# A change to a kernel

A Trainium2 kernel in raw Bass. Each change is traced through the code before it is run; then its result is given, and at the end why.

## The inputs

From the reference program:

~~~python
kernel_name = 'mk_gnn_preln_d4_gnn_r8_56a604'
~~~

The reference program's inputs, by name, type and shape:

~~~text
x: float32 [384, 512]
src: int32 [12672]
dst: int32 [12672]
edge_attr_128: float32 [12672, 128]
edge_type_2: int32 [12672]
L0_gnn_Wq: float32 [512, 512]
L0_gnn_Wk: float32 [512, 512]
L0_gnn_Wv: float32 [512, 512]
L0_gnn_bq: float32 [512]
L0_gnn_bk: float32 [512]
L0_gnn_bv: float32 [512]
L1_gnn_basis1: float32 [30, 512, 512]
L1_gnn_att1: float32 [2, 30]
L1_gnn_gate_w1: float32 [2, 512, 1]
L1_gnn_root1: float32 [512, 512]
L1_gnn_bias1: float32 [512]
L1_gnn_basis2: float32 [30, 512, 512]
L1_gnn_att2: float32 [2, 30]
L1_gnn_gate_w2: float32 [2, 512, 1]
L1_gnn_root2: float32 [512, 512]
L1_gnn_bias2: float32 [512]
L2_gnn_W1: float32 [512, 1024]
L2_gnn_att_src1: float32 [8, 128]
L2_gnn_att_dst1: float32 [8, 128]
L2_gnn_b1: float32 [1024]
L2_gnn_W2: float32 [1024, 512]
L2_gnn_att_src2: float32 [8, 64]
L2_gnn_att_dst2: float32 [8, 64]
L2_gnn_b2: float32 [512]
L3_gnn_W1: float32 [512, 640]
L3_gnn_b1: float32 [512]
L3_gnn_W2: float32 [512, 512]
L3_gnn_b2: float32 [512]
L3_gnn_W_ih: float32 [1536, 512]
L3_gnn_W_hh: float32 [1536, 512]
L3_gnn_b_ih: float32 [1536]
L3_gnn_b_hh: float32 [1536]
L3_gnn_gamma: float32 [512]
L3_gnn_beta: float32 [512]
L3_gnn_run_mean: float32 [512]
L3_gnn_run_var: float32 [512]
~~~

## The kernel

This version passes the check below. Parts that the changes do not touch are left out, as marked.

~~~python
from contextlib import ExitStack
import concourse.bass as bass
import concourse.mybir as mybir
from concourse.alu_op_type import AluOpType as ALU
ACT = mybir.ActivationFunctionType
AX_X = mybir.AxisListType.X
F32 = mybir.dt.float32
F32R = mybir.dt.float32r
BF16 = mybir.dt.bfloat16
F16 = mybir.dt.float16
I32 = mybir.dt.int32
P = 128
N = 384
NT = N // P
F = 512
FC = F // P
E = 12672
ET = E // P
ED = 128
HEADS = 8
D0 = F // HEADS
BASES = 30
REL = 2
LN_EPS = 1e-5
BN_EPS = 1e-5
SLOPE = 0.2
FAR = -1e30
C1, C2 = 128, 64
ROWS = 4
KP = BASES * ROWS
HALF = F // 2
SLOT = 2048
PM = SLOT // F
PB = HALF // ROWS // PM
TB = PB // 4
PS, DS = 3, 4
DB = BASES // 2
EB = 3
SR, VR = 6, 8
NB = 6
BW = N // NB
SLACK = 400
KEY = 1024
LB = 9
WIN = 96
STEP = 32
PAD = 16
LAG = 3
LC = 3
def blocks_of(t):
    per = E // NB
    return [m for m in range(NB) if P * t - SLACK < per * (m + 1) and P * (t + 1) + SLACK > per * m]
VISITS = [(t, m) for t in range(ET) for m in blocks_of(t)]
FIRST = [min(v for v, (t, b) in enumerate(VISITS) if b == m) for m in range(NB)]
LAST = [max(v for v, (t, b) in enumerate(VISITS) if b == m) for m in range(NB)]
PLAIN = [sum(1 for u in range(v + 1) if u not in LAST) for v in range(len(VISITS))]
UPTO = [max(v for v, (u, b) in enumerate(VISITS) if u == t) + 1 for t in range(ET)]
def build(nc, a, out):
    with ExitStack() as ctx:
        def sb(name, shape, dt=F32):
            return ctx.enter_context(nc.sbuf_tensor(name, shape, dt))
        def sem(name):
            return ctx.enter_context(nc.semaphore(name))
        ps = ctx.enter_context(nc.psum_tensor("ps", [P, 8, 512], F32))
        mixm = sb("mixm", [P, 26624])
        ring_d = mixm[:, 0:DS * SLOT].rearrange("p (k n) -> p k n", k=DS)
        ring_p = mixm[:, DS * SLOT:(DS + PS) * SLOT].rearrange("p (k n) -> p k n", k=PS)
        w_mix = [mixm[:, o:o + 4096] for o in (14336, 22528)]
        def w_rows(l, r, c):
            return w_mix[l][:, (r * FC + c) * F:(r * FC + c + 1) * F]
        node = sb("node", [P, 10752])
        roots = node[:, 0:4096].rearrange("p (l c n) -> p l c n", l=2, c=FC)
        wvm = node[:, 4096:5888].rearrange("p (c n) -> p c n", c=FC)
        wqkv = node[:, 5888:6656].rearrange("p (c n) -> p c n", c=FC)
        attT = node[:, 6656:7808].rearrange("p (t n) -> p t n", t=NT)
        qT = node[0:D0, 7808:8192]
# ... lines 77 to 97 left out
        mixc = sb("mixc", [P, 2, BASES, REL])
        spread = sb("spread", [P, 2, 192])
        gw = sb("gw", [P, 2, FC, REL])
        bqk = sb("bqk", [D0, 2])
        stats = sb("stats", [P, NT, 6])
        mv = sb("mv", [P, NT, 2])
# ... lines 104 to 113 left out
        gate = sb("gate", [P, NT, REL])
        ga_w = [mixm[:, 18432:22528].rearrange("p (c n) -> p c n", c=FC),
                mixm[:, 0:4096].rearrange("p (c n) -> p c n", c=2 * FC)]
        ga_wT = [mixm[:, 14336:18432].rearrange("p (j n) -> p j n", j=HEADS),
                 mixm[:, 4096:8192].rearrange("p (j n) -> p j n", j=FC)]
        ga_b = mixm[:, 8192:9728]
        C = [C1, C2]
# ... lines 121 to 163 left out
        with nc.sbuf_tensor("early", [P, 1472], F32) as early:
# ... lines 165 to 172 left out
        with nc.sbuf_tensor("mats", [P, 4, NT, N], F32) as mats:
# ... lines 174 to 179 left out
        nodes_dram = nc.dram_tensor("nodes_scratch", (N, F), F32, kind="Internal").ap()
        ld_x, ld_edge, ld_l0, ld_mixc, ld_l1 = (sem(f"ld_{n}") for n in ("x", "edge", "l0", "mixc", "l1"))
        ld_wvm, ld_row0 = sem("ld_wvm"), sem("ld_row0")
        ld_sp = sem("ld_sp")
        ld_p = [sem(f"ld_p{k}") for k in range(PS)]
        ld_d = [sem(f"ld_d{k}") for k in range(DS)]
        out_sem = sem("out_sem")
# ... lines 187 to 229 left out
        p_used = sem("p_used")
        w_cp = sem("w_cp")
        sp_ok = sem("sp_ok")
        x2_ok = sem("x2_ok")
        ld_ga = [sem("ld_ga0"), sem("ld_ga1")]
        ld_gaT = [sem("ld_gaT0"), sem("ld_gaT1")]
        ld_gaa = sem("ld_gaa")
# ... lines 237 to 294 left out
        gn_v = sem("gn_v")
        gn_s = sem("gn_s")
        out_ok = sem("out_ok")
        bank = [ps[:, b, :] for b in range(8)]
        def bank3(b, w):
            return bank[b][:, 0:NT * w].rearrange("p (t n) -> p t n", t=NT)
        def cols(t):
            return slice(t * P, (t + 1) * P)
        YB = [5, 0, 4, 5, 0, 4, 5, 0]
        OB = [1, 2, 3]
        def hx_banks(g):
            return ([0, 1, 2], 1) if g else ([0, 1, 2, 3, 6, 7], 2)
        mean = node[:, 5888:5888 + F - D0]
        grz = tmp[:, 0:4, :].rearrange("p (b a) n -> p b (a n)", b=2)
        gn = tmp[:, 4:6, :]
        gd = tmp[:, 6:8, :]
        GB = [1, 2, 3, 1, 2, 3, 1, 2, 3]
        block = ctx.enter_context(nc.Block())
        @block.sync
        def _(sp):
            sp.dma_start(edge_i[:], a["edge"]).then_inc(ld_edge, 16)
            sp.dma_start(x[:], a["x"]).then_inc(ld_x, 16)
            sp.dma_start(wqkv, a["wqkv"]).then_inc(ld_l0, 16)
            sp.dma_start(bqk[:], a["bqk"]).then_inc(ld_l0, 16)
            sp.dma_start(spread[0:KP], a["spread"]).then_inc(ld_sp, 16)
            def load_p(b):
                if b >= PS:
                    sp.wait_ge(p_used, b - PS + 1)
                sp.dma_start(ring_p[0:KP, b % PS, :], a["basis_p"][b]).then_inc(ld_p[b % PS], 16)
            load_p(0)
            sp.dma_start(wvm, a["wvm"]).then_inc(ld_wvm, 16)
            for b in range(1, PS):
                load_p(b)
            sp.dma_start(ga_a[0][:], a["ga_a1"]).then_inc(ld_gaa, 16)
            sp.wait_ge(set_ok, 1)
            for e in range(2):
                sp.dma_start(ga_a[1][e * C2:(e + 1) * C2, e], a["ga_a2"][:, e]).then_inc(ld_gaa, 16)
            sp.dma_start(gw[:], a["gw"]).then_inc(ld_l1, 16)
            sp.dma_start(rows[:, 1:3], a["rows"][1:3].partition_broadcast(P)).then_inc(ld_l1, 16)
            for b in range(PS, 8):
                load_p(b)
            sp.dma_start(roots, a["roots"]).then_inc(ld_l1, 16)
            for b in range(8, 24):
                load_p(b)
            sp.dma_start(ga_w[0], a["ga_w1"]).then_inc(ld_ga[0], 16)
            sp.wait_ge(rg_mm, NT)
            sp.dma_start(ga_wT[0], a["ga_w1T"]).then_inc(ld_gaT[0], 16)
            for b in range(24, 2 * PB):
                load_p(b)
            sp.dma_start(w1b[:], a["w1b"]).then_inc(ld_l3, 16)
            sp.dma_start(bn[:], a["bn"]).then_inc(ld_l3, 16)
            sp.wait_ge(p_used, 2 * PB)
            sp.dma_start(ga_b, a["ga_b"].partition_broadcast(P)).then_inc(ld_gab, 16)
            sp.dma_start(b1, a["b1"].partition_broadcast(P)).then_inc(ld_l3, 16)
            sp.wait_ge(mix_done, 4 * BASES)
            sp.dma_start(ga_wT[1], a["ga_w2T"]).then_inc(ld_gaT[1], 16)
            sp.dma_start(ga_w[1], a["ga_w2"]).then_inc(ld_ga[1], 16)
            sp.wait_ge(rg_mm, 2 * NT)
            sp.dma_start(w1a, a["w1a"]).then_inc(ld_l3, 16)
            sp.wait_ge(x2_ok, NT)
            sp.dma_start(b_hh, a["b_hh"].partition_broadcast(P)).then_inc(ld_l3, 16)
            sp.wait_ge(hx_mm, 2 * NT)
            sp.dma_start(w_hh, a["w_hh"]).then_inc(ld_l3, 16)
            sp.dma_start(w_ih, a["w_ih"]).then_inc(ld_ih, 16)
            sp.dma_start(w2, a["w2"]).then_inc(ld_ih, 16)
            sp.wait_ge(pv_used, 2 * HEADS)
            sp.dma_start(b_ih, a["b_ih"].partition_broadcast(P)).then_inc(ld_b3, 16)
            sp.wait_ge(ls_sum, 1)
            def edges(i, first):
                for m in range(LB // LC):
                    if not first:
                        sp.wait_ge(sum_ok, i * LB + (LC * m - LB + LC))
                    at = bass.ds(i * (LB // LC) + m, 1)
                    sp.dma_start(ea[:, m:m + 1, :], a["edge_attr"][:, at, :]).then_inc(ld_ea[m], 16)
                    sp.dma_start(idx[:, m:m + 1, :], a["src_idx"][:, at, :]).then_inc(ld_ea[m], 16)
# ... lines 370 to 379 left out
        def _(pool):
            nc.gpsimd.iota(iota32[:], [[1, N]], base=0, channel_multiplier=0,
                           allow_small_or_imprecise_dtypes=True)
            nc.gpsimd.iota(keys, [[KEY, 2], [1, N]], base=0, channel_multiplier=0,
                           allow_small_or_imprecise_dtypes=True)
            for f, end in ((lo_f, 0), (hi_f, 1)):
                t = 0
                while t < ET:
                    edge = min(blocks_of(t)) if end == 0 else max(blocks_of(t)) + 1
                    u = t
                    while u < ET and edge == (min(blocks_of(u)) if end == 0 else max(blocks_of(u)) + 1):
                        u += 1
                    nc.gpsimd.memset(f[:, t:u], float(BW * edge))
                    t = u
            nc.gpsimd.iota(start_f[:], [[STEP, ET // LB], [0, LB]], base=-PAD, channel_multiplier=0,
                           allow_small_or_imprecise_dtypes=True)
            nc.gpsimd.iota(pidx[:], [[0, 1]], base=0, channel_multiplier=1,
                           allow_small_or_imprecise_dtypes=True).then_inc(consts, 1)
            def load_d(k):
                if k >= DS:
                    pool.wait_ge(mix_done, 4 * (k - DS) + 4)
                pool.dma_start(ring_d[:, k % DS, :], a["basis_d"][k]).then_inc(ld_d[k % DS], 16)
            pool.wait_ge(ld_x, 16)
            pool.dma_start(rows[:, 0], a["rows"][0].partition_broadcast(P)).then_inc(ld_row0, 16)
            pool.dma_start(mixc[:], a["mixc"].partition_broadcast(P)).then_inc(ld_mixc, 16)
            pool.wait_ge(ld_l0, 32)
            for k in range(2 * DB):
                load_d(k)
            for n in range(2 * HEADS):
                pool.wait_ge(exg_ok, n + 1)
                hd = n % HEADS
                nc.gpsimd.tensor_tensor(ex[:, hd % 3], ex[:, hd % 3], cnt, ALU.mult).then_inc(pg_ok, 1)
            nc.gpsimd.memset(pool_mark[:], 0.0).then_inc(marks, 1)
            pool.wait_ge(pn_st, 16)
            def mark(n):
                pool.wait_ge(marks, n)
                nc.gpsimd.tensor_tensor(pool_mark[:], pool_mark[:], pool_mark[:], ALU.add).then_inc(marks, 1)
            def gathers(i, first):
                n = 1 if first else i * (LB + LB // LC) + (1 - LB)
                for q in range(LB):
                    if q % LC == 0:
                        pool.wait_ge(ld_ea[q // LC], i * 32 + 32)
                        mark(n)
                        n = n + 1
                    if not first:
                        pool.wait_ge(lo_ok, i * LB + (q - LB + 1))
                        mark(n)
                        n = n + 1
                    nc.gpsimd.indirect_dma_start(
                        out=got[:, q, :], out_offset=None, in_=nodes_dram,
                        in_offset=bass.IndirectOffsetOnAxis(ap=idx[:, q // LC, q % LC:q % LC + 1], axis=0)
                    ).then_inc(ld_got[q], 16)
            gathers(0, True)
            with pool.Fori(1, ET // LB) as i:
                gathers(i, False)
        @block.scalar
        def _(act):
            def ln_act(s, before=None):
                act.wait_ge(ln_var, s + 1)
                nc.scalar.activation(lnv[:], ve[:], ACT.Ln).then_inc(s_step, 1)
                act.wait_ge(s_step, (s if before is None else before) + 1)
                nc.scalar.activation(y0[:], lnv[:], ACT.Exp, scale=-0.5).then_inc(ln_y, 1)
                act.wait_ge(ln_scale, s + 1)
                for t in range(NT):
                    nc.scalar.activation(h[:, t, :], x[:, t, :], ACT.Relu, bias=nbias[:, t:t + 1],
                                         scale=rstd[:, t:t + 1]).then_inc(h_ok, 1)
            def hT_act(s):
                for c in (1, 3):
                    act.wait_ge(hT_mm, FC * s + c + 1)
                    nc.scalar.copy(hT[:, c, :], bank[c][:, 0:N]).then_inc(hT_s, 1)
            def rows_out(n):
                act.wait_ge(p_used, TB * (n + 1))
                l, q = divmod(n, HALF // 64)
                for r in range(REL):
                    to = w_rows(l, r, q // 2)[64 * (q % 2):64 * (q % 2) + 64, :]
                    nc.scalar.copy(to, bank[6 + n % 2][64 * r:64 * r + 64, :]).then_inc(w_cp, 1)
            def relational_act(l):
                act.wait_ge(gate_mm, l + 1)
                nc.scalar.activation(gate[:], bank3(4, REL), ACT.Sigmoid).then_inc(gate_ok, 1)
                for g in range(REL * FC):
                    act.wait_ge(yT_mm, REL * FC * l + g + 1)
                    nc.scalar.copy(yT[:, g, :], bank[YB[g]][:, 0:N]).then_inc(yT_ok, 1)
            ln_act(0)
            hT_act(0)
            act.wait_ge(ld_l0, 32)
            for n, (t_, b) in enumerate(((qT, 0), (kT, 1))):
                act.wait_ge(l0_mm, n + 1)
                nc.scalar.activation(t_, bank[b][0:D0, 0:N], ACT.Identity,
                                     bias=bqk[:, n:n + 1]).then_inc(qk_ok, 1)
            act.wait_ge(l0_mm, 4)
            nc.scalar.activation(mean, bank[3][:, 0:F - D0], ACT.Identity, scale=1.0 / N).then_inc(mean_ok, 1)
            def block_out(m):
                act.wait_ge(blk_mm, m + 1)
                half = slice(BW * (m % 2), BW * (m % 2) + BW)
                for e, cT in enumerate((c1T, c0T)):
                    nc.scalar.copy(cT[half, m // 2, :], bank[4 + m % 2][BW * e:BW * (e + 1), 0:N]).then_inc(blk_cp, 1)
            rows_out(0)
            block_out(0)
            block_out(1)
            rows_out(1)
            block_out(2)
            block_out(3)
            block_out(4)
            rows_out(2)
            block_out(5)
            for t in range(NT):
                act.wait_ge(cnt_mm, t + 1)
                nc.scalar.copy(cnt[:, t, :], bank[t][:, 0:N]).then_inc(cnt_ok, 1)
            for t in range(NT):
                act.wait_ge(sc_ok, t + 1)
                nc.scalar.activation(att[:, t, :], att[:, t, :], ACT.Exp, bias=smax[:, t:t + 1],
                                     scale=float(D0) ** -0.5, accum_out=ssum[:, t:t + 1]).then_inc(ex_ok, 1)
            act.wait_ge(deg_mm, 1)
            nc.scalar.copy(deg_row[:], bank[5][:, 0:N]).then_inc(deg_ok, 1)
            ln_act(1)
            rows_out(3)
            hT_act(1)
            relational_act(0)
            rows_out(4)
            rows_out(5)
            hT_act(2)
            rows_out(6)
            relational_act(1)
            rows_out(7)
            act.wait_ge(set_ok, 1)
            for g in range(2):
                act.wait_ge(wa_mm, g + 1)
                kc = FC * (g + 1)
                v = bank[4 + g][:, 0:kc * 16].rearrange("p (c e n) -> p c e n", c=kc, e=2)
                for e in range(2):
                    ins = nc.scalar.copy(wa[g][:, :, 32 * e:32 * e + 8], v[:, :, e, :])
                ins.then_inc(wa_ok, 1)
            def attention_act(g):
                nh = C[g]
                act.wait_ge(aT_mm, g + 1)
                nc.scalar.copy(aT, bank[4][0:40, 0:N]).then_inc(aT_ok, 1)
                nc.scalar.copy(aT_hi[:], bank[4][0:HEADS, 0:N]).then_inc(aT_ok, 1)
                banks, per = hx_banks(g)
                for n, b in enumerate(banks):
                    t, part = divmod(n, per)
                    act.wait_ge(hx_mm, (2 * NT if g else 0) + n + 1)
# ... lines 521 to 558 left out
            def window_out(i):
                act.wait_ge(scat, i * LB + LB)
                if not (isinstance(i, int) and i == 0):
                    act.wait_ge(z_used, i)
                nc.scalar.copy(zs, bank[7][0:WIN, :]).then_inc(z_ok, 1)
            def upper(i, first, width):
                for q in range(LB):
                    if width == WIN and q == 2 and not first:
                        window_out(i - 1)
                    act.wait_ge(sum_ok, i * LB + (q + 1))
                    if not (first and q < 3):
                        act.wait_ge(scat, i * LB + (q - 2))
                    nc.scalar.activation(m_hi[:, q % 3, :], got[:, q, :], ACT.Relu).then_inc(hi_ok, 1)
            def all_upper(width):
                upper(0, True, width)
                upper(1, False, width)
                with act.Fori(2, ET // LB) as i:
                    upper(i, False, width)
                if width == WIN:
                    window_out(ET // LB - 1)
# ... lines 579 to 589 left out
        def _(dve):
            steps = [0]
            def link(ins):
                steps[0] += 1
                ins.then_inc(v_step, 1)
                dve.wait_ge(v_step, steps[0])
            def ln_vec(s, fill=()):
                for t in range(NT):
                    ins = nc.vector.bn_stats(stats[:, t, :], x[:, t, :])
                link(ins)
                for t in range(NT):
                    ins = nc.vector.bn_aggr(mv[:, t, :], stats[:, t, :])
                link(ins)
                nc.vector.tensor_scalar(ve[:], mv[:, :, 1], LN_EPS, None, ALU.add).then_inc(ln_var, 1)
                for u in fill:
                    mix(u)
                dve.wait_ge(ln_y, s + 1)
                link(nc.vector.tensor_tensor(y1[:], y0[:], y0[:], ALU.mult))
                link(nc.vector.tensor_tensor(y1[:], y1[:], ve[:], ALU.mult))
                link(nc.vector.tensor_scalar(y1[:], y1[:], -0.5, 1.5, ALU.mult, ALU.add))
                link(nc.vector.tensor_tensor(rstd[:], y0[:], y1[:], ALU.mult))
                nc.vector.scalar_tensor_tensor(out=nbias[:], in0=mv[:, :, 0], scalar=-1.0, in1=rstd[:],
                                               op0=ALU.mult, op1=ALU.mult).then_inc(ln_scale, 1)
            def hT_vec(s):
                for c in (0, 2):
                    dve.wait_ge(hT_mm, FC * s + c + 1)
                    nc.vector.tensor_copy(hT[:, c, :], bank[c][:, 0:N]).then_inc(hT_v, 1)
            flat = mixc[:].rearrange("p l b r -> p (l b) r")
            def mix(u):
                layer, b = divmod(u, BASES)
                k = u // 2
                dve.wait_ge(ld_d[k % DS], 16 * (k // DS + 1))
                basis = ring_d[:, k % DS, (u % 2) * REL * F:(u % 2 + 1) * REL * F]
                for r in range(REL):
                    acc = w_mix[layer][:, (r * FC + 2) * F:(r * FC + 4) * F]
                    scale = flat[:, u:u + 1, r]
                    if b == 0:
                        nc.vector.tensor_scalar(acc, basis, scale, None, ALU.mult).then_inc(mix_done, 1)
                    else:
                        dve.wait_ge(mix_done, 2 * u + r - 1)
                        nc.vector.scalar_tensor_tensor(out=acc, in0=basis, scalar=scale, in1=acc,
                                                       op0=ALU.mult, op1=ALU.add).then_inc(mix_done, 1)
            def gated(l):
                dve.wait_ge(gate_ok, l + 1)
                for r in range(REL):
                    for t in range(NT):
                        nc.vector.tensor_scalar(gx[:, r, t, :], h[:, t, :], gate[:, t, r:r + 1], None,
                                                ALU.mult).then_inc(gx_ok, 1)
# ... lines 638 to 668 left out
            dve.wait_ge(ld_x, 16)
            ln_vec(0)
            dve.wait_ge(out_mm, 1)
            nc.vector.tensor_copy(outside_i[:], bank[5][:, 511:512]).then_inc(out_set, 1)
# ... lines 673 to 676 left out
            def make_s(k, at):
                nc.vector.tensor_scalar(oh_s[:, k, :], keys[:, 0, :], src_f[:, at], None, ALU.is_equal)
            def make_d(k, m, at):
                nc.vector.tensor_scalar(oh_d[:, k], keys[:, :, BW * m:BW * (m + 1)], v_f[:, at], None,
                                        ALU.is_equal).then_inc(oh_ok, 1)
            def visited(v):
                if v in LAST:
                    dve.wait_ge(blk_mm, LAST.index(v) + 1)
                else:
                    dve.wait_ge(oh_used, PLAIN[v])
            dve.wait_ge(out_set, 1)
            strays = dve.value_load(outside_i[0:1, 0:1])
            with dve.If(strays > 0):
                for m in range(NB):
                    for q in range(EB):
                        if m:
                            dve.wait_ge(oh_used, m * ET + q - EB + 1)
                        make_s(q, slice(q, q + 1))
                        make_d(q, m, slice(q, q + 1))
                    with dve.Fori(1, ET // EB) as i:
                        for q in range(EB):
                            dve.wait_ge(oh_used, i * EB + (m * ET + q - EB + 1))
                            make_s(q, bass.ds(i * EB + q, 1))
                            make_d(q, m, bass.ds(i * EB + q, 1))
            with dve.Else():
                for v, (t, m) in enumerate(VISITS):
                    if m == blocks_of(t)[0]:
                        if t >= SR:
                            visited(UPTO[t - SR] - 1)
                        make_s(t % SR, slice(t, t + 1))
                    if v >= VR:
                        visited(v - VR)
                    make_d(v % VR, m, slice(t, t + 1))
            def both_types(k):
                dve.wait_ge(blk_cp, 4 * (k + 1))
                nc.vector.tensor_tensor(cntT[:, k, :], c0T[:, k, :], c1T[:, k, :], ALU.add).then_inc(cntT_ok, 1)
            both_types(0)
            both_types(1)
            dve.wait_ge(ld_row0, 16)
            dve.wait_ge(l0_mm, 3)
            for t in range(NT):
                ins = nc.vector.tensor_tensor(v7[:, t, :], bank3(2, D0)[:, t, :], rows[:, 0, F - D0:F], ALU.add)
            ins.then_inc(v_ok, 1)
            both_types(2)
            for t in range(NT):
                dve.wait_ge(cnt_ok, t + 1)
                dve.wait_ge(sc_mm, t + 1)
                link(nc.vector.scalar_tensor_tensor(out=att[:, t, :], in0=cnt[:, t, :], scalar=0.5,
                                                    in1=bank[3 + t][:, 0:N], op0=ALU.is_gt, op1=ALU.mult))
                link(nc.vector.reduce_max(smax[:, t:t + 1], att[:, t, :], AX_X))
                nc.vector.tensor_scalar(smax[:, t:t + 1], smax[:, t:t + 1], -float(D0) ** -0.5, None,
                                        ALU.mult).then_inc(sc_ok, 1)
            dve.wait_ge(mean_ok, 1)
            link(nc.vector.tensor_tensor(mean, mean, rows[:, 0, 0:F - D0], ALU.add))
            for t in range(NT):
                nc.vector.tensor_tensor(x[:, t, 0:F - D0], x[:, t, 0:F - D0], mean, ALU.add)
            for j in range(NT):
                dve.wait_ge(attT_mm, j + 1)
                nc.vector.tensor_copy(attT[:, j, :], bank[j][:, 0:N]).then_inc(attT_ok, 1)
            dve.wait_ge(ex_ok, NT)
            link(nc.vector.reciprocal(srec[:], ssum[:]))
            dve.wait_ge(ld_mixc, 16)
            mix(0)
            dve.wait_ge(o7_mm, 1)
            for t in range(NT):
                ins = nc.vector.scalar_tensor_tensor(out=x[:, t, F - D0:F], in0=bank3(4, D0)[:, t, :],
                                                     scalar=srec[:, t:t + 1], in1=x[:, t, F - D0:F],
                                                     op0=ALU.mult, op1=ALU.add)
            link(ins)
            ln_vec(1, (1,))
            mix(2)
            hT_vec(1)
            mix(3)
            gated(0)
            dve.wait_ge(ld_l1, 48)
            for t in range(NT):
                nc.vector.tensor_tensor(x[:, t, :], x[:, t, :], rows[:, 2, :], ALU.add)
            for u in range(4, 34):
                mix(u)
            for t in range(NT):
                dve.wait_ge(rg_mm, t + 1)
                link(nc.vector.tensor_tensor(h[:, t, :], bank[OB[t]], rows[:, 1, :], ALU.add))
                nc.vector.tensor_scalar(h[:, t, :], h[:, t, :], 0.0, None, ALU.max).then_inc(h2_ok, 1)
            mix(34)
            hT_vec(2)
            mix(35)
            gated(1)
            for u in range(36, 60):
                mix(u)
            dve.wait_ge(yT_mm, 2 * REL * FC)
            for t in range(NT):
                nc.vector.tensor_tensor(cnt[:, t, cols(t)], cnt[:, t, cols(t)], ident[:], ALU.add)
                ins = nc.vector.tensor_tensor(cntT[:, t, cols(t)], cntT[:, t, cols(t)], ident[:], ALU.add)
            link(ins)
            nc.vector.tensor_scalar(far, cntT, 0.5, FAR, ALU.is_lt, ALU.mult)
            nc.vector.memset(hx[0][:, :, :, C1], 1.0)
            for t in range(NT):
                dve.wait_ge(rg_mm, NT + t + 1)
                nc.vector.tensor_tensor(x[:, t, :], x[:, t, :], bank[OB[t]], ALU.add).then_inc(x2_ok, 1)
            dve.wait_ge(x2_ok, NT)
            ln_vec(2)
            hT_vec(3)
            def attention_vec(g):
# ... lines 780 to 855 left out
            link(ins)
            ln_vec(3)
            hT_vec(4)
            dve.wait_ge(bn_y, 1)
# ... lines 860 to 887 left out
            def lower(i, q):
                dve.wait_ge(hi_ok, i * LB + (q + 1))
                nc.vector.scalar_tensor_tensor(out=m_lo[:, q % 3, :], in0=got[:, q % LB, :], scalar=0.0,
                                               in1=m_hi[:, q % 3, :].bitcast(F32), op0=ALU.max,
                                               op1=ALU.subtract).then_inc(lo_ok, 1)
            def messages(i, first, width):
                d = dstw_f if width == WIN else dst_f
                for q in range(LB):
                    dve.wait_ge(ld_got[q], i * 16 + 16)
                    dve.wait_ge(pre_mm, i * LB + (q + 1))
                    nc.vector.tensor_tensor(got[:, q, :], got[:, q, :], bank[4 + q % 3], ALU.add).then_inc(sum_ok, 1)
                    if not (first and q < 3):
                        dve.wait_ge(scat, i * LB + (q - 2))
                    nc.vector.tensor_scalar(oh_r[:, q % 3, 0:width], iota32[:, 0:width],
                                            d[:, bass.ds(i * LB + q, 1)], None, ALU.is_equal)
                    if not (first and q < 1):
                        lower(i, q - 1)
            def all_messages(width):
                messages(0, True, width)
                with dve.Fori(1, ET // LB) as i:
                    messages(i, False, width)
# ... lines 909 to 939 left out
        def _(pe):
            def chain(o, pairs, first=True, last=True):
                for n, (l, r) in enumerate(pairs):
                    ins = nc.tensor.matmul(o, l, r, start=first and n == 0, stop=last and n == len(pairs) - 1)
                return ins
            def transpose_h():
                for c in range(FC):
                    for t in range(NT):
                        ins = nc.tensor.transpose(bank[c][:, cols(t)], h[:, t, cols(c)], ident[:])
                    ins.then_inc(hT_mm, 1)
            def attention_vectors(g):
                pe.wait_ge(ld_gaT[g], 16)
                if g == 0:
                    pe.wait_ge(ld_gaa, 48)
                    v = bank[4][:, 0:FC * 16].rearrange("p (c e n) -> p c e n", c=FC, e=2)
                    for c in range(FC):
                        for hd in range(HEADS):
                            ins = nc.tensor.matmul(v[:, c, :, hd], ga_wT[0][:, hd, cols(c)], ga_a[0][:, hd, :],
                                                   start=True, stop=True)
                else:
                    v = bank[5][:, 0:2 * FC * 16].rearrange("p (c e n) -> p c e n", c=2 * FC, e=2)
                    for c in range(2 * FC):
                        for j in range(FC):
                            ins = nc.tensor.matmul(v[:, c, :, 2 * j:2 * j + 2].rearrange("p s e -> p e s"),
                                                   ga_wT[1][:, j, cols(c)], ga_a[1][:, :, j, :],
                                                   start=True, stop=True)
                ins.then_inc(wa_mm, 1)
            def mix_rows(b):
                n = b // TB
                if b == 0:
                    pe.wait_ge(ld_sp, 16)
                if b % TB == 0 and n >= 2:
                    pe.wait_ge(w_cp, REL * (n - 1))
                pe.wait_ge(ld_p[b % PS], 16 * (b // PS + 1))
                for m in range(PM):
                    j = b % TB * PM + m
                    ins = nc.tensor.matmul(bank[6 + n % 2],
                                           spread[0:KP, b // PB, 60 - ROWS * j:188 - ROWS * j],
                                           ring_p[0:KP, b % PS, m * F:(m + 1) * F], start=j == 0, stop=j == 15)
                ins.then_inc(p_used, 1)
            def relational(l, fill):
                pe.wait_ge(hT_v, 2 * (l + 2))
                pe.wait_ge(hT_s, 2 * (l + 2))
                pe.wait_ge(ld_l1, 48)
                for t in range(NT):
                    ins = chain(bank3(4, REL)[:, t, :], [(hT[:, c, cols(t)], gw[:, l, c, :]) for c in range(FC)])
                ins.then_inc(gate_mm, 1)
                for t in range(NT):
                    chain(bank[OB[t]], [(hT[:, c, cols(t)], roots[:, l, c, :]) for c in range(FC)], last=False)
                pe.wait_ge(gx_ok, REL * NT * (l + 1))
                if l == 0:
                    pe.wait_ge(deg_ok, 1)
                for g in range(REL * FC):
                    r, c = divmod(g, FC)
                    cT = (c0T, c1T)[r]
                    if g >= 3:
                        pe.wait_ge(yT_ok, REL * FC * l + g - 2)
                    chain(bank[YB[g]][:, 0:N], [(gx[:, r, j, cols(c)], cT[:, j, :]) for j in range(NT)]
                          ).then_inc(yT_mm, 1)
                for b in fill:
                    mix_rows(b)
                pe.wait_ge(yT_ok, REL * FC * (l + 1))
                if l == 1:
                    attention_vectors(0)
                def products(c, last=False):
                    for t in range(NT):
                        ins = chain(bank[OB[t]], [(yT[:, r * FC + c, cols(t)], w_rows(l, r, c)) for r in range(REL)],
                                    first=False, last=last)
                        if last:
                            ins.then_inc(rg_mm, 1)
                for c in range(2):
                    pe.wait_ge(w_cp, REL * (4 * l + 2 * c + 2))
                    products(c)
                pe.wait_ge(mix_done, 2 * BASES * (l + 1))
                products(2)
                products(3, True)
            pe.wait_ge(ident_ok, 1)
            pe.wait_ge(out_cnt, 1)
            nc.tensor.matmul(bank[5][:, 511:512], ones[:], outside[:], start=True, stop=True).then_inc(out_mm, 1)
            pe.wait_ge(h_ok, NT)
            transpose_h()
            pe.wait_ge(hT_v, 2)
            pe.wait_ge(hT_s, 2)
            pe.wait_ge(ld_l0, 32)
            for n in range(2):
                chain(bank[n][0:D0, 0:N], [(wqkv[:, c, D0 * n:D0 * (n + 1)], hT[:, c, :]) for c in range(FC)]
                      ).then_inc(l0_mm, 1)
            for t in range(NT):
                ins = chain(bank3(2, D0)[:, t, :], [(hT[:, c, cols(t)], wqkv[:, c, 2 * D0:3 * D0])
                                                    for c in range(FC)])
            ins.then_inc(l0_mm, 1)
            mix_rows(0)
            pe.wait_ge(hsum_ok, 1)
            pe.wait_ge(ld_wvm, 16)
            chain(bank[3][:, 0:F - D0], [(hsum[:, c:c + 1].to_broadcast([P, P]), wvm[:, c, :])
                                         for c in range(FC)]).then_inc(l0_mm, 1)
            def zeros(banks, first):
                for b in banks:
                    ins = nc.tensor.matmul(bank[b], zero[:, 0:1].to_broadcast([P, P]),
                                           zero[:, 0:1].to_broadcast([P, 512]), start=first, stop=not first)
                return ins
            def count(s, k, m, first, last):
                for_s, for_d = oh_s[:, s, :], oh_d[:, k].rearrange("p e n -> p (e n)")
                return nc.tensor.matmul(bank[4 + m % 2][:, 0:N], for_d, for_s, start=first, stop=last)
            pe.wait_ge(out_set, 1)
            strays = pe.value_load(outside_i[0:1, 0:1])
            with pe.If(strays > 0):
                early_rows = {0: range(1, 4), 2: range(4, 8), 5: range(8, 12)}
                for m in range(NB):
                    for b in early_rows.get(m, ()):
                        mix_rows(b)
                    if m >= 2:
                        pe.wait_ge(blk_cp, 2 * (m - 1))
                    zeros([4 + m % 2], True)
                    with pe.Fori(0, ET // EB) as i:
                        for q in range(EB):
                            pe.wait_ge(oh_ok, i * EB + (m * ET + q + 1))
                            count(q, q, m, False, False).then_inc(oh_used, 1)
                    zeros([4 + m % 2], False).then_inc(blk_mm, 1)
            with pe.Else():
                mix_rows(1)
                mix_rows(2)
                for v, (t, m) in enumerate(VISITS):
                    if v == FIRST[m] and m >= 2:
                        pe.wait_ge(blk_cp, 2 * (m - 1))
                    pe.wait_ge(oh_ok, v + 1)
                    ins = count(t % SR, v % VR, m, v == FIRST[m], v == LAST[m])
                    ins.then_inc(blk_mm if v == LAST[m] else oh_used, 1)
                    if v + 1 == UPTO[t] and t % 10 == 9:
                        mix_rows(3 + t // 10)
            pe.wait_ge(qk_ok, 2)
            pe.wait_ge(mean_ok, 1)
            pe.wait_ge(v_ok, 1)
            for k in range(NT):
                pe.wait_ge(cntT_ok, k + 1)
                for t in range(NT):
                    ins = nc.tensor.transpose(bank[t][:, cols(k)], cntT[:, k, cols(t)], ident[:])
                    if k == NT - 1:
                        ins.then_inc(cnt_mm, 1)
                pe.wait_ge(blk_cp, (4, 10, 12)[k])
                nc.tensor.matmul(bank[3 + k][:, 0:N], qT[:, cols(k)], kT, start=True, stop=True).then_inc(sc_mm, 1)
            mix_rows(12)
            pe.wait_ge(cnt_ok, NT)
            pe.wait_ge(ex_ok, NT)
            for j in range(NT):
                for t in range(NT):
                    ins = nc.tensor.transpose(bank[j][:, cols(t)], att[:, t, cols(j)], ident[:])
                ins.then_inc(attT_mm, 1)
            mix_rows(13)
            pe.wait_ge(attT_ok, NT)
            for t in range(NT):
                ins = chain(bank3(4, D0)[:, t, :], [(attT[:, j, cols(t)], v7[:, j, :]) for j in range(NT)])
            ins.then_inc(o7_mm, 1)
            chain(bank[5][:, 0:N], [(ones[:], cnt[:, t, :]) for t in range(NT)]).then_inc(deg_mm, 1)
            for b in (14, 15, 16):
                mix_rows(b)
            pe.wait_ge(h_ok, 2 * NT)
            transpose_h()
            mix_rows(17)
            relational(0, range(18, 24))
            mix_rows(24)
            mix_rows(25)
            pe.wait_ge(h2_ok, NT)
            transpose_h()
            mix_rows(26)
            mix_rows(27)
            relational(1, range(28, 32))
            attention_vectors(1)
            def attention(g):
                nh, kc, inT = C[g], FC * (g + 1), (oT if g else hT)
                done = g * HEADS
                pe.wait_ge(wa_ok, 2)
                chain(bank[4][0:40, 0:N], [(wa[g][:, c, :], inT[:, c, :]) for c in range(kc)]).then_inc(aT_mm, 1)
                pe.wait_ge(aT_ok, 2 * g + 1)
                for t in range(NT):
                    ins = nc.tensor.transpose(bank3(5, 40)[:, t, :], aT[:, cols(t)], ident[0:40, 0:40])
                ins.then_inc(ac_mm, 1)
                pe.wait_ge(ld_ga[g], 16)
                banks, per = hx_banks(g)
                pe.wait_ge(aT_ok, 2 * g + 2)
                pe.wait_ge(aT_lo_ok, g + 1)
                steps = [(n, c) for n in range(len(banks)) for c in range(kc)]
                share = -(-len(steps) // HEADS)
                for hd in range(HEADS):
                    if hd == 1:
                        pe.wait_ge(ac_ok, g + 1)
                    if hd >= 2:
                        pe.wait_ge(far_ok, done + hd - 1)
                    chain(bank[4 + hd % 2][:, 0:N], [(pick[0:HEADS, hd:hd + 1].to_broadcast([HEADS, P]), s_)
                                                     for s_ in (aT_hi[:], aT_lo[:])]).then_inc(as_mm, 1)
                    for n, c in steps[hd * share:(hd + 1) * share]:
                        t, part = divmod(n, per)
                        ins = nc.tensor.matmul(bank[banks[n]], inT[:, c, cols(t)],
                                               ga_w[g][:, c, part * F:(part + 1) * F], start=c == 0, stop=c == kc - 1)
                        if c == kc - 1:
                            ins.then_inc(hx_mm, 1)
                pe.wait_ge(rc_ok, g + 1)
                for t in range(NT):
                    ins = nc.tensor.transpose(bank[4][0:64, cols(t)],
                                              rcols[:, t].rearrange("p e n -> p (e n)").bitcast(F32), ident[:])
                ins.then_inc(rT_mm, 1)
                pe.wait_ge(rT_ok, g + 1)
                pe.wait_ge(hx_ok, 2 * NT + g * NT)
                def row_terms(hd):
                    n = done + hd
                    if hd >= 2:
                        pe.wait_ge(lr_ok, n - 1)
                    for e in range(2):
                        both = slice(32 * e, 32 * e + 2 * HEADS)
                        nc.tensor.matmul(bank[4 + 2 * e + hd % 2][:, 0:N],
                                         pick[both, hd:hd + 1].to_broadcast([2 * HEADS, P]),
                                         rT[both, :], start=True, stop=True).then_inc(rb_mm, 1)
                row_terms(0)
                row_terms(1)
                for hd in range(HEADS):
                    n = done + hd
                    if hd + 2 < HEADS:
                        row_terms(hd + 2)
                    pe.wait_ge(pg_ok, n + 1)
                    if n >= 2:
                        pe.wait_ge(pv_used, n - 1)
                    o = bank3(hd % 2, nh + 1)
                    for j in range(NT):
                        ins = chain(o[:, j, :], [(ex[:, hd % 3, t, cols(j)], hx[g][:, t, hd, :])
                                                 for t in range(NT)])
                    ins.then_inc(pv_mm, 1)
# ... lines 1166 to 1200 left out
            def edge_part(i, q, first):
                if q % LC == 0:
                    pe.wait_ge(ld_ea[q // LC], i * 32 + 32)
                if not (first and q < 3):
                    pe.wait_ge(sum_ok, i * LB + (q - 2))
                nc.tensor.matmul(bank[4 + q % 3], ea[:, q // LC, cols(q % LC)], w1b[:], start=True, stop=True
                                 ).then_inc(pre_mm, 1)
            def scatter_all(i, q):
                pe.wait_ge(lo_ok, i * LB + (q + 1))
                for c in range(FC):
                    for m in (m_hi, m_lo):
                        ins = nc.tensor.matmul(bank[c][:, PAD:PAD + N], m[:, q % 3, cols(c)], oh_r[:, q % 3, :],
                                               start=False, stop=False)
                ins.then_inc(scat, 1)
            def scatter(i, q):
                if q == 0 and not (isinstance(i, int) and i == 0):
                    pe.wait_ge(z_ok, i)
                pe.wait_ge(lo_ok, i * LB + (q + 1))
                for m in (m_hi, m_lo):
                    ins = nc.tensor.matmul(bank[7][0:WIN, :], oh_r[:, q % 3, 0:WIN], m[:, q % 3, :],
                                           start=m is m_hi and q == 0, stop=m is m_lo and q % LB == LB - 1)
                ins.then_inc(scat, 1)
            def sums_all():
# ... lines 1224 to 1233 left out
            def sums_windows():
                def add_window(i):
                    pe.wait_ge(z_ok, i + 1)
                    for c in range(FC):
                        ins = nc.tensor.matmul(bank[c][:, bass.ds(i * STEP, WIN)], zs[:, cols(c)],
                                               ident[0:WIN, 0:WIN], start=False, stop=False)
                    ins.then_inc(z_used, 1)
                def turn(i, first):
                    for q in range(LB):
                        edge_part(i, q, first)
                        if not (first and q < LAG):
                            scatter(i, q - LAG)
                        if q == 4 and not first:
                            add_window(i - 1)
                turn(0, True)
# ... lines 1249 to 1265 left out
            for t in range(NT):
                for e in range(3):
                    if t == 2 and e == 2:
                        pe.wait_ge(gs_v, 1)
                    chain(bank[(3 + 3 * t + e) % 8], [(mT[:, c, cols(t)], w_ih[:, c, e * F:(e + 1) * F])
                                                      for c in range(FC)]).then_inc(gi_mm, 1)
def kernel(**inputs):
# ... lines 1273 to 1275 left out
    def get(name):
        return np.asarray(inputs[name])
    def chunks(w):
        return w.reshape(-1, P, w.shape[1]).transpose(1, 0, 2)
    def by_rows(basis):
        return basis.reshape(BASES, PB, PM, ROWS, F).transpose(1, 3, 0, 2, 4).reshape(PB, KP, SLOT)
    def by_pairs(basis):
        return basis.reshape(DB, 2, 2, P, F).transpose(0, 3, 1, 2, 4).reshape(DB, P, SLOT)
    basis = [get("L1_gnn_basis1"), get("L1_gnn_basis2")]
    spread = np.zeros((ROWS, BASES, 2, 3, 64), np.float32)
    for l in range(2):
        for i in range(ROWS):
            spread[i, :, l, 0:REL, 60 + i] = get(f"L1_gnn_att{l + 1}").T
    spread = spread.reshape(KP, 2, 192)
    lay = {
        "x": chunks(get("x")),
        "edge": np.stack([get(n).reshape(ET, P).T for n in ("src", "dst", "edge_type_2")], axis=1),
        "wqkv": chunks(np.concatenate([get(f"L0_gnn_W{n}")[:, F - D0:] for n in "qkv"], axis=1)),
        "bqk": np.stack([get("L0_gnn_bq")[F - D0:], get("L0_gnn_bk")[F - D0:]], axis=1),
        "wvm": chunks(get("L0_gnn_Wv")[:, :F - D0]),
        "rows": np.stack([get("L0_gnn_bv"), get("L1_gnn_bias1"), get("L1_gnn_bias2")]),
        "mixc": np.stack([get("L1_gnn_att1").T, get("L1_gnn_att2").T]),
        "gw": np.stack([get(f"L1_gnn_gate_w{l}")[:, :, 0].reshape(REL, FC, P).transpose(2, 1, 0) for l in (1, 2)], axis=1),
        "roots": np.stack([chunks(get("L1_gnn_root1")), chunks(get("L1_gnn_root2"))], axis=1),
        "spread": spread,
        "basis_p": np.concatenate([by_rows(b[:, :HALF]) for b in basis]),
        "basis_d": np.concatenate([by_pairs(b[:, HALF:]) for b in basis]),
        "ga_w1": chunks(get("L2_gnn_W1")),
        "ga_w1T": chunks(get("L2_gnn_W1").T),
        "ga_w2": chunks(get("L2_gnn_W2")),
# ... lines 1306 to 1323 left out
    for name, v in lay.items():
        v = np.ascontiguousarray(v)
        arrays[f"{name}_dram"] = v
        aps[name] = nc.dram_tensor(f"{name}_dram", v.shape, mybir.dt.from_np(v.dtype), kind="ExternalInput").ap()
    out = nc.dram_tensor("out_dram", (N, F), F32, kind="ExternalOutput").ap()
# ... lines 1329 to 1332 left out
~~~

## The check

Each version is built for the chip and then run in the instruction-level simulator with its race detector on. The run must end, and the outputs must be finite and agree with the reference within bounds. A version can fail by a data race, a semaphore race, a deadlock, NaN or inf, wrong values, a read of memory that it has not written, or a refusal by the build. The simulator fills memory that was never written with NaN and refuses most reads of bytes that still belong to an earlier tile.

## Change 1, to the kernel above

~~~diff
--- before.py
+++ after.py
@@ -314,17 +314,17 @@
         def _(sp):
             sp.dma_start(edge_i[:], a["edge"]).then_inc(ld_edge, 16)
             sp.dma_start(x[:], a["x"]).then_inc(ld_x, 16)
-            sp.dma_start(wqkv, a["wqkv"]).then_inc(ld_l0, 16)
-            sp.dma_start(bqk[:], a["bqk"]).then_inc(ld_l0, 16)
-            sp.dma_start(spread[0:KP], a["spread"]).then_inc(ld_sp, 16)
             def load_p(b):
                 if b >= PS:
                     sp.wait_ge(p_used, b - PS + 1)
                 sp.dma_start(ring_p[0:KP, b % PS, :], a["basis_p"][b]).then_inc(ld_p[b % PS], 16)
+            sp.dma_start(spread[0:KP], a["spread"]).then_inc(ld_sp, 16)
             load_p(0)
+            sp.dma_start(wqkv, a["wqkv"]).then_inc(ld_l0, 16)
+            sp.dma_start(bqk[:], a["bqk"]).then_inc(ld_l0, 16)
+            load_p(1)
             sp.dma_start(wvm, a["wvm"]).then_inc(ld_wvm, 16)
-            for b in range(1, PS):
-                load_p(b)
+            load_p(2)
             sp.dma_start(ga_a[0][:], a["ga_a1"]).then_inc(ld_gaa, 16)
             sp.wait_ge(set_ok, 1)
             for e in range(2):
@@ -334,12 +334,12 @@
             for b in range(PS, 8):
                 load_p(b)
             sp.dma_start(roots, a["roots"]).then_inc(ld_l1, 16)
-            for b in range(8, 24):
+            sp.dma_start(ga_w[0], a["ga_w1"]).then_inc(ld_ga[0], 16)
+            for b in range(8, 28):
                 load_p(b)
-            sp.dma_start(ga_w[0], a["ga_w1"]).then_inc(ld_ga[0], 16)
             sp.wait_ge(rg_mm, NT)
             sp.dma_start(ga_wT[0], a["ga_w1T"]).then_inc(ld_gaT[0], 16)
-            for b in range(24, 2 * PB):
+            for b in range(28, 2 * PB):
                 load_p(b)
             sp.dma_start(w1b[:], a["w1b"]).then_inc(ld_l3, 16)
             sp.dma_start(bn[:], a["bn"]).then_inc(ld_l3, 16)
@@ -402,7 +402,7 @@
             pool.wait_ge(ld_x, 16)
             pool.dma_start(rows[:, 0], a["rows"][0].partition_broadcast(P)).then_inc(ld_row0, 16)
             pool.dma_start(mixc[:], a["mixc"].partition_broadcast(P)).then_inc(ld_mixc, 16)
-            pool.wait_ge(ld_l0, 32)
+            pool.wait_ge(ld_wvm, 16)
             for k in range(2 * DB):
                 load_d(k)
             for n in range(2 * HEADS):
@@ -479,8 +479,8 @@
             rows_out(1)
             block_out(2)
             block_out(3)
+            rows_out(2)
             block_out(4)
-            rows_out(2)
             block_out(5)
             for t in range(NT):
                 act.wait_ge(cnt_mm, t + 1)
@@ -489,13 +489,13 @@
                 act.wait_ge(sc_ok, t + 1)
                 nc.scalar.activation(att[:, t, :], att[:, t, :], ACT.Exp, bias=smax[:, t:t + 1],
                                      scale=float(D0) ** -0.5, accum_out=ssum[:, t:t + 1]).then_inc(ex_ok, 1)
+            rows_out(3)
             act.wait_ge(deg_mm, 1)
             nc.scalar.copy(deg_row[:], bank[5][:, 0:N]).then_inc(deg_ok, 1)
             ln_act(1)
-            rows_out(3)
             hT_act(1)
+            rows_out(4)
             relational_act(0)
-            rows_out(4)
             rows_out(5)
             hT_act(2)
             rows_out(6)
@@ -698,6 +698,9 @@
                             dve.wait_ge(oh_used, i * EB + (m * ET + q - EB + 1))
                             make_s(q, bass.ds(i * EB + q, 1))
                             make_d(q, m, bass.ds(i * EB + q, 1))
+                dve.wait_ge(ld_mixc, 16)
+                for u in range(8):
+                    mix(u)
             with dve.Else():
                 for v, (t, m) in enumerate(VISITS):
                     if m == blocks_of(t)[0]:
@@ -707,6 +710,10 @@
                     if v >= VR:
                         visited(v - VR)
                     make_d(v % VR, m, slice(t, t + 1))
+                    if v + 1 == UPTO[t] and t % 12 == 11:
+                        if t == 11:
+                            dve.wait_ge(ld_mixc, 16)
+                        mix(t // 12)
             def both_types(k):
                 dve.wait_ge(blk_cp, 4 * (k + 1))
                 nc.vector.tensor_tensor(cntT[:, k, :], c0T[:, k, :], c1T[:, k, :], ALU.add).then_inc(cntT_ok, 1)
@@ -735,23 +742,22 @@
                 nc.vector.tensor_copy(attT[:, j, :], bank[j][:, 0:N]).then_inc(attT_ok, 1)
             dve.wait_ge(ex_ok, NT)
             link(nc.vector.reciprocal(srec[:], ssum[:]))
-            dve.wait_ge(ld_mixc, 16)
-            mix(0)
+            mix(8)
             dve.wait_ge(o7_mm, 1)
             for t in range(NT):
                 ins = nc.vector.scalar_tensor_tensor(out=x[:, t, F - D0:F], in0=bank3(4, D0)[:, t, :],
                                                      scalar=srec[:, t:t + 1], in1=x[:, t, F - D0:F],
                                                      op0=ALU.mult, op1=ALU.add)
             link(ins)
-            ln_vec(1, (1,))
-            mix(2)
+            ln_vec(1, (9,))
+            mix(10)
             hT_vec(1)
-            mix(3)
+            mix(11)
             gated(0)
             dve.wait_ge(ld_l1, 48)
             for t in range(NT):
                 nc.vector.tensor_tensor(x[:, t, :], x[:, t, :], rows[:, 2, :], ALU.add)
-            for u in range(4, 34):
+            for u in range(12, 34):
                 mix(u)
             for t in range(NT):
                 dve.wait_ge(rg_mm, t + 1)
@@ -1016,6 +1022,7 @@
             pe.wait_ge(ident_ok, 1)
             pe.wait_ge(out_cnt, 1)
             nc.tensor.matmul(bank[5][:, 511:512], ones[:], outside[:], start=True, stop=True).then_inc(out_mm, 1)
+            mix_rows(0)
             pe.wait_ge(h_ok, NT)
             transpose_h()
             pe.wait_ge(hT_v, 2)
@@ -1028,7 +1035,7 @@
                 ins = chain(bank3(2, D0)[:, t, :], [(hT[:, c, cols(t)], wqkv[:, c, 2 * D0:3 * D0])
                                                     for c in range(FC)])
             ins.then_inc(l0_mm, 1)
-            mix_rows(0)
+            mix_rows(1)
             pe.wait_ge(hsum_ok, 1)
             pe.wait_ge(ld_wvm, 16)
             chain(bank[3][:, 0:F - D0], [(hsum[:, c:c + 1].to_broadcast([P, P]), wvm[:, c, :])
@@ -1044,7 +1051,7 @@
             pe.wait_ge(out_set, 1)
             strays = pe.value_load(outside_i[0:1, 0:1])
             with pe.If(strays > 0):
-                early_rows = {0: range(1, 4), 2: range(4, 8), 5: range(8, 12)}
+                early_rows = {0: range(2, 4), 2: range(4, 8), 4: range(8, 12), 5: range(12, 14)}
                 for m in range(NB):
                     for b in early_rows.get(m, ()):
                         mix_rows(b)
@@ -1057,16 +1064,14 @@
                             count(q, q, m, False, False).then_inc(oh_used, 1)
                     zeros([4 + m % 2], False).then_inc(blk_mm, 1)
             with pe.Else():
-                mix_rows(1)
-                mix_rows(2)
                 for v, (t, m) in enumerate(VISITS):
                     if v == FIRST[m] and m >= 2:
                         pe.wait_ge(blk_cp, 2 * (m - 1))
                     pe.wait_ge(oh_ok, v + 1)
                     ins = count(t % SR, v % VR, m, v == FIRST[m], v == LAST[m])
                     ins.then_inc(blk_mm if v == LAST[m] else oh_used, 1)
-                    if v + 1 == UPTO[t] and t % 10 == 9:
-                        mix_rows(3 + t // 10)
+                    if v + 1 == UPTO[t] and t % 8 == 7:
+                        mix_rows(2 + t // 8)
             pe.wait_ge(qk_ok, 2)
             pe.wait_ge(mean_ok, 1)
             pe.wait_ge(v_ok, 1)
@@ -1078,32 +1083,31 @@
                         ins.then_inc(cnt_mm, 1)
                 pe.wait_ge(blk_cp, (4, 10, 12)[k])
                 nc.tensor.matmul(bank[3 + k][:, 0:N], qT[:, cols(k)], kT, start=True, stop=True).then_inc(sc_mm, 1)
-            mix_rows(12)
+            mix_rows(14)
             pe.wait_ge(cnt_ok, NT)
             pe.wait_ge(ex_ok, NT)
             for j in range(NT):
                 for t in range(NT):
                     ins = nc.tensor.transpose(bank[j][:, cols(t)], att[:, t, cols(j)], ident[:])
                 ins.then_inc(attT_mm, 1)
-            mix_rows(13)
+            mix_rows(15)
             pe.wait_ge(attT_ok, NT)
             for t in range(NT):
                 ins = chain(bank3(4, D0)[:, t, :], [(attT[:, j, cols(t)], v7[:, j, :]) for j in range(NT)])
             ins.then_inc(o7_mm, 1)
             chain(bank[5][:, 0:N], [(ones[:], cnt[:, t, :]) for t in range(NT)]).then_inc(deg_mm, 1)
-            for b in (14, 15, 16):
+            for b in (16, 17, 18):
                 mix_rows(b)
             pe.wait_ge(h_ok, 2 * NT)
             transpose_h()
-            mix_rows(17)
-            relational(0, range(18, 24))
-            mix_rows(24)
-            mix_rows(25)
+            mix_rows(19)
+            relational(0, range(20, 26))
+            mix_rows(26)
             pe.wait_ge(h2_ok, NT)
             transpose_h()
-            mix_rows(26)
             mix_rows(27)
-            relational(1, range(28, 32))
+            mix_rows(28)
+            relational(1, range(29, 32))
             attention_vectors(1)
             def attention(g):
                 nh, kc, inT = C[g], FC * (g + 1), (oT if g else hT)
~~~

### Trace

1. Hunks, in order.
- SP start: `spread` and `load_p(0)` go ahead of `wqkv` and `bqk`; `load_p(1)` precedes `wvm` and `load_p(2)` follows it (`ld_sp`, `ld_p`, `ld_l0`, `ld_wvm`).
- SP later: the `ga_w[0]` load (mixm 18432:22528) moves from after `load_p(23)` to after `roots`; loads 8..27 precede the `rg_mm` wait, and 28..31 follow `ga_wT[0]`.
- Pool: the wait before `load_d` changes from `ld_l0` 32 to `ld_wvm` 16.
- ACT: `rows_out(2)` before `block_out(4)`, `rows_out(3)` before the `deg_mm` wait, `rows_out(4)` before `relational_act(0)`.
- DVE: mixes 0..7 move into both counting branches; 8..11 take the later single places, then 12..33.
- PE: `mix_rows` 0 and 1 come earlier; 2..13 fall in the counting; 14..31 are redistributed (banks 6, 7).

2. Constants. PB = 256/4/4 = 16 and TB = 4, so n = b//4, with bank 6 for even n and bank 7 for odd n. ET = 99. E//NB = 2112 edges per block.

3. Does each `mix_rows` number occur once, in order? Before the branch: 0, 1. In Else, `t % 8 == 7` gives t = 7, 15, ..., 95, twelve calls, b = 2..13. In If: 2-3, 4-7, 8-11, 12-13. Afterwards: 14, 15, 16-18, 19, 20-25, 26, 27, 28, 29-31. That is 0..31 on either path, so `start=j == 0` and `stop=j == 15` fall at the right calls and `ld_p` waits step by 16 per slot.

4. Is `mix_rows(0)` legal so early? It waits `ld_sp` 16 and `ld_p[0]` 16. SP issues both DMAs with no wait ahead of them except that of none: `load_p(0)` has b < PS. It writes bank 6, while the work up to block 0 uses banks 0-3 and 5. Group n=0 then stays open through b=3; the other matmuls use other banks, so no `start` clears its bits.

5. Else branch, PE against ACT. Block spans from `blocks_of`: block 0 ends at t=19, 1 at 36, 2 at 52, 3 at 69, 4 at 85, 5 at 98; first tiles are 29 for block 2, 46 for 3, 62 for 4, 79 for 5.
- `rows_out(0)` needs `p_used` 4, which b=3 gives at t=15. `block_out(0)` follows t=19, so block 2's wait for `blk_cp` 2 at t=29 is met.
- `block_out(1)` follows t=36, meeting `blk_cp` 4 at t=46. `rows_out(1)` needs 8 (b=7, t=47), then `block_out(2)` meets 6 at t=62.
- `block_out(3)` follows t=69 and meets 8 at t=79. `rows_out(2)` needs 12 (b=11, t=79), before block 4 ends at 85.
- `mix_rows(8)` at t=55 wants `w_cp` 2, and `mix_rows(12)` at t=87 wants 4. Both come from rows_out calls that are already possible. No cycle here.

6. If branch. At m=4, b=8..11 want `w_cp` 2; rows_out(0) has it after b=3. The following `blk_cp` 6 needs rows_out(1), whose `p_used` 8 came at m=2. At m=5, b=12 wants `w_cp` 4 from the same call. `blk_cp` 8 comes from block_out(3), ahead of rows_out(2). It drains.

7. After counting. `rows_out(3)` wants `p_used` 16: b=15 is issued after the attT transposes, which need `ex_ok`, already posted by ACT before rows_out(3). b=16 wants `w_cp` 6, b=20 wants 8: met by rows_out(2) and (3). `rows_out(4)` wants 20, and `mix_rows(19)` precedes relational(0). b=24, inside relational(0), wants 10, which rows_out(4) posts before ACT serves the gate. This also keeps b=24 from overwriting bank 6 before it is copied. b=28 wants 12 from rows_out(5), which needs `p_used` 24; ACT is free after relational_act(0). rows_out(6) needs 28, reached at b=27; rows_out(7) needs 32, reached by the fill 29-31 before products wait on `w_cp` 16.

8. Can SP stall before `rg_mm`? `load_p(27)` wants `p_used` 25, from b=24 in relational(0)'s fill. Those precede the products that post `rg_mm`. `mix_rows(25)` needs only load 25, issued at `p_used` 23. Loads 26 and 27 are both out before the wait, and load 28 wants 26 after layer 0 is done. `ga_wT[0]` over w_mix[0] still waits for `rg_mm` NT, when layer 0's weight reads have finished.

9. Pool. Ring_d is mixm 0:8192, disjoint from `wqkv` in `node` and from ring_p at 8192:14336. The first four loads have no earlier printed reader. Load k=4 wants `mix_done` 4, given by mixes 0 and 1. The last, k=29, wants 104, which is mix(51) r=1. Dropping `ld_l0` on Pool removes no wait that Pool's printed operands need; PE and ACT keep their own.

10. DVE mixes. In Else, `t % 12 == 11` gives t = 11, ..., 95, so u = 0..7; the If loop gives the same. Then 8, 9 (fill), 10, 11, 12..33: no gap. The `ld_mixc` wait precedes mix(0) in both branches. Data for u=7 is k=3, `ld_d[3]` 16, issued without `mix_done`. For u=1, r=0 waits `mix_done` 1, i.e. mix(0)'s first product, so the accumulator is ordered. `mix` does not touch `steps`, so `v_step` counts agree across branches.

11. Does a mix overwrite rows_out's data? Mix writes w_mix[0] columns 1024:2048 and 3072:4096 (c = 2, 3); rows_out writes c = 0, 1. Disjoint. Early rows_out(4) writes w_mix[1] c = 0; layer 0 products read w_mix[0] only.

12. Could something unseen sit under the new early writes? `ga_w[0]` now lands at `p_used` 5, during counting, and mix(0..7) write w_mix[0] while the one-hots live. Among the names whose placement is printed, 18432:22528 holds `ga_w[0]` alone, and w_mix[0] is shared only with `ga_wT[0]`. The one-hots' placement is among the lines left out, so no overlap is shown and none is assumed. `gx` and `yT` serve layer 1 again, after the old `ga_w[0]` load, so they could not have shared it.

13. DMA sums: `ld_l0` 32, `ld_l1` 48 and `ld_gaa` 48 are waited for at full totals. The Trainium skill's DMA page says only the full count means all data landed; reordering issues leaves that intact.

14. Forecast: counts, bank reuse and ring reuse all close. The riskiest new access is the mixes' early write of w_mix[0] beside `rows_out`, closed by the c = 2, 3 slice in `acc`; the early `ga_w[0]` load keeps some doubt because some aliases are unprinted. A pass is expected.

Verdict before the run: it passes the check (chance of passing: 84 in 100).

### Result

The version passed the check. It also gave the right result on a Trainium2 chip.

## Why change 1 passed

A near version failed with a data race:

~~~text
RaceCondition: Single-core race (core 0)
WRITE(mixm) without proper synchronization with prior op WRITE(mixm) that updates ld_p2 to 128, but this WRITE only waited on ld_p2 >= 112. Both are SDMA packets (numbered per (queue, engine) ring, over the whole run, in the order their producers registered them): prior is packets on HWDGE queue of SP (qSPDynamicHW) engines 0,1,2,3,4,5,6,7,8,9,10,11,12,13,14 (#36 on engine 0); current is packets on HWDGE queue of SP (qSPDynamicHW) engines 0,1,2,3,4,5,6,7,8,9,10,11,12,13,14 (#37 on engine 0): same ring (engine 0), but no packet from #36 up to (not including) #37 carries DMB or WB, and a bit on  [cut]
[cut]
~~~

From that version to this one:

~~~diff
--- before.py
+++ after.py
@@ -336,11 +336,9 @@
             sp.dma_start(roots, a["roots"]).then_inc(ld_l1, 16)
             sp.dma_start(ga_w[0], a["ga_w1"]).then_inc(ld_ga[0], 16)
-            for b in range(8, 24):
-                load_p(b)
-            for b in range(8, 24):
+            for b in range(8, 28):
                 load_p(b)
             sp.wait_ge(rg_mm, NT)
             sp.dma_start(ga_wT[0], a["ga_w1T"]).then_inc(ld_gaT[0], 16)
-            for b in range(24, 2 * PB):
+            for b in range(28, 2 * PB):
                 load_p(b)
             sp.dma_start(w1b[:], a["w1b"]).then_inc(ld_l3, 16)
~~~

The easiest place to break is the refill of `ring_p`. In this version `range(PS, 8)`, `range(8, 28)` and `range(28, 2 * PB)` follow the first three loads, so each number is loaded once and in rising order. Only then does `sp.wait_ge(p_used, b - PS + 1)` in `load_p` protect a slot: load b waits for `mix_rows(b - 3)`, the last reader of that slot. That call itself waited on `ld_p` for the slot's previous load, so the earlier DMA write is ordered too.

The near version ran `range(8, 24)` twice. Slot 2 takes b = 2, 5, 8, 11, 14, 17, 20 and 23, so load 23 raises `ld_p2` to 128. SP had by then waited only for `p_used` 21, posted by `mix_rows(20)`, which waited for `ld_p[2]` 112. The repeated `load_p(8)` asks for `p_used` 6, already met, and overwrites slot 2 while load 23 may still be landing. The message gives exactly these values: prior write to 128, current write waited on 112.

The rule comes from the message and from the Trainium skill's DMA page: two DMA writes of the same bytes on one queue are not ordered by issue, and a wait for the full completion count orders them. The earlier `ga_w[0]` load goes to 18432:22528, away from the ring and from both `w_mix` ranges.

The trace in hindsight. The forecast was right. Steps 3 and 8 come nearest the deciding point: step 3 counts every `mix_rows` number once, and step 8 follows loads 25 to 28 against `p_used`. Neither states that the `load_p` numbers are also unique and rising, nor links load b through `mix_rows(b - 3)` to the previous `ld_p` count, so step 14's claim that "ring reuse" closes is only partly shown. Step 14 named the mixes' early write as the riskiest access; the near version's failure lay in the ring. Steps 9 and 12 rested partly on left-out lines for other tenants of the early-written ranges. The passing run settles that doubt for the simulated path, and the chip run gave the right result.

To carry over. When the loops that refill a DMA ring are re-split, list the load numbers across all loops and check that each occurs once and in order, because a wait computed from the number does not protect a slot against a repeated load.
